# A change to a kernel

A Trainium2 kernel in raw Bass. Each change is traced through the code before it is run; then its result is given, and at the end why.

## The inputs

From the reference program:

~~~python
kernel_name = 'mk_gnn_ffn_d1_gnn_r8_8d9202'
~~~

The reference program's inputs, by name, type and shape:

~~~text
x: float32 [6250, 256]
src: int32 [206250]
dst: int32 [206250]
L0_gnn_W: float32 [256, 256]
L0_gnn_b: float32 [256]
L0_gnn_prelu_a: float32 [256]
L0_ffn_Wr: float32 [256, 8]
L0_ffn_br: float32 [8]
L0_ffn_W1: float32 [8, 256, 512]
L0_ffn_b1: float32 [8, 512]
L0_ffn_W2: float32 [8, 512, 256]
L0_ffn_b2: float32 [8, 256]
L0_ffn_gamma: float32 [256]
L0_ffn_beta: float32 [256]
~~~

## The kernel

This version passes the check below. Parts that the changes do not touch are left out, as marked.

~~~python
from contextlib import ExitStack
import concourse.bass as bass
from concourse import mybir
ALU = mybir.AluOpType
ACT = mybir.ActivationFunctionType
AXX = mybir.AxisListType.X
F32 = mybir.dt.float32
F32R = mybir.dt.float32r
BF16 = mybir.dt.bfloat16
I32 = mybir.dt.int32
U32 = mybir.dt.uint32
ds = bass.ds
P = 128
# ... lines 14 to 16 left out
GN = 8
GROUPS = P // GN
CPG = 3
WINDOWS = ((0, 6), (2, 8), (5, 8))
ROWS = GROUPS * CPG
STEPS = 4
SG = GROUPS // STEPS
SC = SG * CPG
SEGS = 2
# ... lines 26 to 35 left out
def gnn_ffn_kernel(nc, a, out, E):
    x, src, dst, pairs = a["x"], a["src"], a["dst"], a["pairs"]
    N, D = out.shape
    NX, _, F = a["W1"].shape
    T = -(-N // P)
    REST = N - (T - 1) * P
    KD, KF = D // P, F // P
    COLS = edge_columns(E)
    EDGES = P * COLS
    KEYS = GN * T
# ... lines 46 to 49 left out
    WIN = [(lo * T, hi * T) for lo, hi in WINDOWS]
    WIN_AT = [sum(hi - lo for lo, hi in WIN[:j]) * SG for j in range(CPG + 1)]
    HSTEPS = COLS // SC
    SEG = COLS // SEGS
# ... lines 54 to 56 left out
    NRANGE = COLS // RANGE
    BATCH = P * U
    MAXB = -(-EDGES // BATCH) + 1
    BIG = float(EDGES)
# ... lines 61 to 66 stand in the diff
    assert HSTEPS % 2 == 0 and STEPS % 2 == 0 and KEYS <= 512 and MID <= 256
    assert WIN[0][0] == 0 and WIN[1][1] == WIN[2][1] == KEYS and WIN[1][0] <= WIN[0][1]
    x1_dram = nc.dram_tensor("x1_dram", (T * P, D), F32, kind="Internal").ap()
    starts_dram = nc.dram_tensor("starts_dram", (T, GROUPS), I32, kind="Internal").ap()
    h_table = nc.dram_tensor("h_table", (T * P, 2 * D), F32, kind="Internal").ap()
    with ExitStack() as ctx:
        def sb(name, shape, dt=F32):
            return ctx.enter_context(nc.sbuf_tensor(name, shape, dt))
        def sem(name):
            return ctx.enter_context(nc.semaphore(name))
# ... lines 77 to 79 left out
        iota = sb("iota", [P, P])
        iota_src = sb("iota_src", [P, P, SC], BF16)
        iota_key = sb("iota_key", [P, KEYS, SG], BF16)
        order = sb("order", [ROWS, ROWS], BF16)
        ones = sb("ones", [P, P])
# ... lines 85 to 95 left out
        below = sb("below", [P, 4 * GROUPS + 1])
        before = sb("before", [T, T])
# ... lines 98 to 101 left out
        unsorted = sb("unsorted", [P, 1])
        overfull = sb("overfull", [P, SEGS])
        deg_sb = sb("deg_sb", [P, T])
        cum = sb("cum", [T, 4 * GROUPS + 1])
        total = sb("total", [T, GROUPS])
        width = sb("width", [T, 5, GROUPS])
        lost = sb("lost", [T, 4])
# ... lines 109 to 119 left out
        hot_win = [[hot_key[:, k, WIN_AT[j]:WIN_AT[j + 1]].rearrange("p (n c) -> p n c", c=SG) for j in range(CPG)] for k in range(2)]
        hot_blk = [hot_key[:, k, 0:T * SC].rearrange("p (n c) -> p n c", c=SC) for k in range(2)]
        hot_run = [hot_key[:, k, 0:3 * T * SC].rearrange("p (v n c) -> p v n c", v=3, c=SC) for k in range(2)]
        turned = sb("turned", [P, 2, 2, ROWS], BF16)
        xsum = sb("xsum", [P, T])
        neg_mean = sb("neg_mean", [P, T])
# ... lines 126 to 129 left out
        sd1 = sb("sd1", [P, T])
        rstd = sb("rstd", [P, T])
# ... lines 132 to 149 left out
        ADJ_AT = TAB_AT + T * 2 * D * WORD
        REGION_END = ADJ_AT + 2 * P * T * WORD
        assert nc.sbuf_base <= TAB_AT, (nc.sbuf_base, TAB_AT)
        def tenants(at, end=REGION_END):
# ... lines 154 to 164 left out
        room = tenants(ADJ_AT)
        adj = [room(f"adj{k}", [P, P * T], F32R) for k in range(2)]
        xs = tenants(ADJ_AT)("xs", [P, T, D])
        room = tenants(TAB_AT, ADJ_AT)
        dst_all = room("dst_all", [P, COLS + 1], I32)
        falls = room("falls", [P, COLS])
        ends = room("ends", [P, COLS])
        position = room("position", [P, COLS])
# ... lines 173 to 175 left out
        run_pos = room("run_pos", [P, SEGS, RUNS + 1], I32)
        run_int = [room(f"run_int{i}", [P, SEGS, RUNS], I32) for i in range(6)]
        run_val = room("run_val", [P, 4, RSTEPS * SC], BF16)
        low_i = room("low_i", [P, COLS], I32)
# ... lines 180 to 185 stand in the diff
        xn = [x1[:, 0, :], x1[:, 1, :], xin[:, 0, :], xin[:, 1, :]]
        xnT = zst
        room = tenants(ADJ_AT)
# ... lines 189 to 203 left out
        room = tenants(TAB_AT)
# ... lines 205 to 220 left out
        banks = [ctx.enter_context(nc.psum_tensor(f"bank{i}", [P, 512], F32)) for i in range(8)]
        h_ps, turn_ps, deg = banks[0:2], banks[2:4], banks[4]
        cum_ps, off_ps, flag_ps = banks[5], banks[6], banks[7]
        adj_ps, acc, zsum, rt_ps = banks[0:SG], banks[4:6], banks[6], banks[7]
        edge_ps = banks[7][:, 0:2 * ROWS]
        lim_ps = banks[0:2]
        table_ps = [banks[2][0:1, 128 * k:128 * k + T] for k in range(3)]
# ... lines 228 to 233 stand in the diff
        dve_pro = sem("dve_pro")
        xstat = sem("xstat")
        sd_made = sem("sd_made")
        xn_ready = sem("xn_ready")
        xn_turned = sem("xn_turned")
        xnT_ready = sem("xnT_ready")
        h_made = sem("h_made")
# ... lines 241 to 246 stand in the diff
        gen_hist = sem("gen_hist")
        cum_made = sem("cum_made")
        off_made = sem("off_made")
# ... lines 250 to 253 left out
        lo_made = sem("lo_made")
# ... lines 255 to 259 left out
        hot_ready = sem("hot_ready")
# ... lines 261 to 287 left out
        rt = sem("rt")
# ... lines 289 to 304 left out
        norm = sem("norm")
        pow_ready = sem("pow_ready")
# ... lines 307 to 325 stand in the diff
        def hold(eng, semaphore, value):
            eng.wait_ge(semaphore, value)
            eng.sem_inc(held, 1)
        def tile(buf, t):
            return buf[:, ds(t, 1), :].rearrange("p o d -> p (o d)")
# ... lines 331 to 343 left out
        def _(sp):
            sp.sem_inc(res_free, 2)
            sp.dma_start(dst_all[:, 0:COLS], dst[0:EDGES].rearrange("(p c) -> p c", p=P)).then_inc(edges_in, 16)
            with nc.allow_non_contiguous_dma(reason="the edge after each partition's last, once"):
                sp.dma_start(dst_all[:, COLS:COLS + 1], dst[COLS:COLS + EDGES].rearrange("(p c) -> p c", p=P)[:, 0:1]).then_inc(edges_in, 16)
            for i, (lo, hi) in enumerate(x_parts):
                sp.dma_start(xs[:, lo:hi, :], x[lo * P:hi * P, :].rearrange("(t p) d -> p t d", p=P)).then_inc(x_in[i], 16)
            sp.dma_start(W[:, :, :], a["W"].rearrange("(k p) n -> p k n", p=P)).then_inc(weights_in, 16)
            sp.dma_start(Wr[:, :, :], a["Wr"].rearrange("(k p) n -> p k n", p=P)).then_inc(weights_in, 16)
            sp.dma_start(br[:, :], a["br"].rearrange("(o n) -> o n", o=1)).then_inc(weights_in, 16)
            for buf, name in ((bias_bc, "b"), (slope_bc, "prelu_a"), (gamma_bc, "gamma"), (beta_bc, "beta")):
                sp.dma_start(buf[:, :], a[name].rearrange("(o n) -> o n", o=1).to_broadcast([P, D])).then_inc(weights_in, 16)
            sp.wait_ge(dve_pro, STARTS)
# ... lines 357 to 360 left out
            with sp.If(is_dense(sp)):
                def load_edges(d, k):
                    hold(sp, raw_free, d + 1)
                    for g in range(GROUPS):
                        e = nc.s_assert_within(sp.value_load(starts_row[0:1, ds(d * GROUPS + g, 1)]), 0, EDGES,
                                               skip_runtime_bounds_check_because="counts of edges sum to at most all of them")
                        sp.dma_start(raw[g * CPG:(g + 1) * CPG, k, :, :].rearrange("j p s -> j (p s)"),
                                     pairs[ds(e, P * CPG), :].rearrange("(j p) s -> j (p s)", j=CPG)).then_inc(raw_in[k], 16)
# ... lines 369 to 372 left out
            with sp.Else():
                sp.wait_ge(lo_made, T + 2)
# ... lines 375 to 377 left out
                with sp.Fori(0, T) as d:
                    start, n, first = block_edges(sp, d)
                    with sp.Fori(0, n) as j:
                        b = first + j
                        at = nc.s_assert_within(start + j * BATCH, 0, EDGES, skip_runtime_bounds_check_because="a block's last batch starts before its last edge")
                        def edges(t, lo, hi):
                            return t[ds(at, BATCH)].rearrange("(p u) -> p u", u=U)[:, lo:hi]
                        for h, (lo, hi) in enumerate(PARTS):
                            sp.wait_ge(slot_free, b * U + hi)
                            sp.dma_start(src_ix[h][:, :], edges(src, lo, hi)).then_inc(src_in[h], 16)
# ... lines 388 to 391 left out
            sp.wait_ge(rt, ROUTE_IX)
            chosen = [sp.value_load(route_ix[0:1, k:k + 1], min_val=0, max_val=NX - 1) for k in range(TOP_K)]
            for k, e in enumerate(chosen):
                sp.dma_start(W1e[:, k, :, :], a["W1"][ds(e, 1), :, :].rearrange("e (k p) f -> p (e k) f", p=P)).then_inc(w1_in, 16)
                with nc.allow_non_contiguous_dma(reason="512 biases, once"):
                    sp.dma_start(b1e[:, k, :], a["b1"][ds(e, 1), :].rearrange("e (k p) -> p (e k)", p=P)).then_inc(w1_in, 16)
            for k, e in enumerate(chosen):
                sp.dma_start(W2e[:, k, :, :], a["W2"][ds(e, 1), :, :].rearrange("e (k p) d -> p (e k) d", p=P)).then_inc(w2_in, 16)
                sp.dma_start(b2e[:, k, :], a["b2"][ds(e, 1), :].to_broadcast([P, D])).then_inc(w2_in, 16)
            def store(t, kk, n):
                sp.wait_ge(done, t * 2 + (2 * GT * 2 + 2))
                sp.dma_start(out[ds(t * P, n), :], res[0:n, kk, :]).then_inc(res_stored, 16)
# ... lines 404 to 408 left out
            store(T - 1, 0, REST)
        @block.gpsimd
# ... lines 411 to 418 stand in the diff
                                          (row_i[:, :], [[0, 1]], 0, THIRD)):
                g.iota(buf, pattern, base=base, channel_multiplier=m, allow_small_or_imprecise_dtypes=True).then_inc(consts, 1)
            for buf, value in ((ident, 0.0), (order, 0.0), (ones, 1.0), (zero, 0.0), (before, 1.0), (below, 1.0), (eps, LN_EPS), (neg_half, -0.5)):
                g.memset(buf[:, :], value).then_inc(consts, 1)
            pool.wait_ge(consts, N_CONSTS - 6 - CPG)
            g.affine_select(out=ident[:, :], in_=ident[:, :], compare_op=ALU.not_equal, fill=1.0, base=0,
                            pattern=[[-1, P]], channel_multiplier=1).then_inc(consts, 1)
            g.affine_select(out=before[:, :], in_=before[:, :], compare_op=ALU.is_gt, fill=0.0, base=0,
                            pattern=[[1, T]], channel_multiplier=-1).then_inc(consts, 1)
            for j in range(CPG):
                cols = order[:, j * GROUPS:(j + 1) * GROUPS]
                g.affine_select(out=cols, in_=cols, compare_op=ALU.not_equal, fill=1.0, base=-j,
                                pattern=[[-CPG, GROUPS]], channel_multiplier=1).then_inc(consts, 1)
            for i, (n, node) in enumerate(((GROUPS + 1, 0), (GROUPS, WINDOWS[2][0]), (GROUPS, WINDOWS[0][1]), (GROUPS, WINDOWS[1][0]))):
                cols = below[:, i * GROUPS + min(i, 1):i * GROUPS + min(i, 1) + n]
                g.affine_select(out=cols, in_=cols, compare_op=ALU.is_gt, fill=0.0, base=node,
                                pattern=[[GN, n]], channel_multiplier=-1).then_inc(consts, 1)
            def load_tile(d, k):
                g.dma_start(xin[:, k, :], x[ds(d * P, P), :]).then_inc(tile_in[k], 16)
# ... lines 438 to 441 left out
            def add_bias(d):
                hold(pool, low_kept, d + 3)
                pool.wait_ge(epi, d * EPI + (EPI + 1))
                g.tensor_tensor(low_b[:, :], low[:, :], bias_bc[:, :], ALU.add).then_inc(low_biased, 1)
            def store_x1(d, k):
                hold(pool, epi, d * EPI + (2 * EPI + 4))
                g.dma_start(x1_dram[ds(d * P, P), :], x1[:, k, :]).then_inc(x1_stored[k], 16)
# ... lines 449 to 451 left out
            def add_z(d, k, n):
                hold(pool, zsum_done, d + 2)
                pool.wait_ge(epi, d * EPI + 3 * EPI)
                g.tensor_tensor(zacc[0:n, :], zacc[0:n, :], zst[0:n, k, :], ALU.add).then_inc(zsum_done, 1)
            with pool.If(is_dense(pool)):
                def ends(d, k, turn, ahead=True):
# ... lines 458 to 463 left out
                pool.wait_ge(lo_made, T + 2)
# ... lines 465 to 476 left out
            with pool.Else():
                pool.wait_ge(lo_made, T + 2)
                for buf, pattern, m in ((gpos, [[RANGE, NRANGE]], COLS), (block_node, [[P, T]], 0), (batch_starts, [[BATCH, MAXB]], 0)):
                    g.iota(buf[:, :], pattern, base=0, channel_multiplier=m, allow_small_or_imprecise_dtypes=True).then_inc(g_consts, 1)
                pool.wait_ge(table_ready, 1)
                pool.wait_ge(h_stored, 16)
                def gathers(d, nodes):
                    load_tile(d, 0)
                    _, n, first = block_edges(pool, d)
# ... lines 486 to 505 left out
            def prepare(gr, k, n, ahead):
                hold(pool, done, gr * (2 * GT) + 2 * GT)
                hold(pool, z_made, gr * GT + n)
                g.tensor_tensor(zb[:, k, 0:n, :], zf[:, k, 0:n, :], bc(b2w, n), ALU.add).then_inc(prep, 1)
                g.tensor_tensor(x1b[:, k, 0:n, :], x1f[:, k, 0:n, :], bc(beta_bc, n), ALU.add).then_inc(prep, 1)
# ... lines 511 to 513 left out
            def power(t):
                hold(pool, norm, t * NORM + 3 * NORM)
                g.tensor_tensor(rstdf[:, ds(t, 1)], vare[:, ds(t, 1)], neg_half[:, :], ALU.pow).then_inc(pow_ready, 1)
# ... lines 517 to 519 left out
            pool.wait_ge(rt, ROUTE_END)
# ... lines 521 to 535 left out
        def _(dve):
            v = nc.vector
            pro = [0]
            def step(ins):
                pro[0] += 1
                ins.then_inc(dve_pro, 1)
            def settled():
                dve.wait_ge(dve_pro, pro[0])
# ... lines 544 to 552 left out
            step(v.memset(runs[:, :, :], 0.0))
            step(v.memset(run_val[:, :, :], 0.0))
            step(v.tensor_tensor(ends[:, :], dst_all[:, 0:COLS], dst_all[:, 1:COLS + 1], ALU.is_lt))
# ... lines 556 to 567 stand in the diff
            for r in range(ROUNDS):
                for i in range(SEGS):
                    seg = slice(i * SEG, (i + 1) * SEG)
                    step(v.max(runs[:, i, r * 8:(r + 1) * 8], mark[r % 2][:, seg]))
# ... lines 572 to 597 left out
            v.tensor_copy(ident_r[:, :], ident[:, :]).then_inc(consts, 1)
            v.tensor_scalar(first_key[:, :], block_key[:, :], row_key[:, :], None, ALU.add).then_inc(decoded, 1)
            dve.wait_ge(runs_checked, 1)
            v.tensor_copy(runs_flag[:, :], flag_ps[0:1, 8:9]).then_inc(runs_flag_ready, 1)
            def one_hot(hot, numbers, values):
                n, c = hot.shape[1], hot.shape[2]
                return v.tensor_tensor(hot, numbers, values.rearrange("p (o c) -> p o c", o=1).to_broadcast([P, n, c]), ALU.is_equal)
            with dve.If(by_runs(dve)):
                def run_step(c, k):
                    cols = ds(c * SC, SC)
                    dve.wait_ge(counted, c + 1)
                    one_hot(hot_run[k][:, 2], iota_src[:, 0:T, :], run_val[:, 1, cols]).then_inc(run_hit, 1)
                    one_hot(hot_src[:, k, :, :], iota_src[:, :, :], run_val[:, 0, cols]).then_inc(ones_ready, 1)
                    dve.wait_ge(run_hit, c + 1)
                    for i in range(2):
                        v.tensor_tensor(hot_run[k][:, i], hot_run[k][:, 2],
                                        run_val[:, 2 + i, cols].rearrange("p (o c) -> p o c", o=1).to_broadcast([P, T, SC]), ALU.mult).then_inc(ones_ready, 1)
# ... lines 615 to 617 left out
            with dve.Else():
                def degree_step(c, k):
                    dve.wait_ge(counted, c + 1)
                    one_hot(hot_src[:, k, :, :], iota_src[:, :, :], low7[:, ds(c * SC, SC)]).then_inc(ones_ready, 1)
                    one_hot(hot_blk[k], iota_src[:, 0:T, :], high[:, ds(c * SC, SC)]).then_inc(ones_ready, 1)
                v.tensor_scalar(low_i[:, :], dst_all[:, 0:COLS], P - 1, None, ALU.bitwise_and).then_inc(gen_hist, 1)
                v.tensor_scalar(high_i[:, :], dst_all[:, 0:COLS], P.bit_length() - 1, None, ALU.logical_shift_right).then_inc(gen_hist, 1)
# ... lines 625 to 631 left out
            lo, hi = x_parts[-1]
# ... lines 633 to 643 left out
            step(v.tensor_copy(deg_sb[:, :], deg[:, 0:T]))
            settled()
            step(v.tensor_tensor(deg_sb[:, :], deg_sb[:, :], deg[:, T:2 * T], ALU.add))
            assert pro[0] == DEG
# ... lines 648 to 653 stand in the diff
            step(v.tensor_copy(total[:, :], cum[:, GROUPS:GROUPS + 1].to_broadcast([T, GROUPS])))
            for i, at in enumerate((1, GROUPS + 1, 2 * GROUPS + 1, 3 * GROUPS + 1)):
                step(v.tensor_tensor(width[:, i, :], cum[:, at:at + GROUPS], cum[:, 0:GROUPS], ALU.subtract))
            settled()
            step(v.scalar_tensor_tensor(out=width[:, 4, :], in0=width[:, 0, :], scalar=float(P), in1=width[:, 2, :], op0=ALU.min, op1=ALU.subtract))
            settled()
            for i, (w, most) in enumerate(((0, CPG * P), (1, 2 * P), (3, P), (4, 0))):
                step(v.tensor_scalar(width[:, w, :], width[:, w, :], float(most), None, ALU.is_gt, ALU.add, accum_out=lost[:, i:i + 1]))
            assert pro[0] == CUM
            dve.wait_ge(off_made, 1)
            step(v.tensor_tensor(starts[:, :], cum[:, 0:GROUPS], off_ps[0:T, 0:GROUPS], ALU.add))
# ... lines 665 to 692 stand in the diff
                dve.wait_ge(acc_ready, d + 1)
                dve.wait_ge(low_biased, d + 2)
                v.scalar_tensor_tensor(out=agg[:, :], in0=acc[k][:, 0:D], scalar=dinv[:, ds(d, 1)], in1=low_b[:, :],
                                       op0=ALU.mult, op1=ALU.add).then_inc(epi, 1)
                dve.wait_ge(epi, e + 1)
                v.scalar_tensor_tensor(out=neg[:, :], in0=agg[:, :], scalar=0.0, in1=slope_bc[:, :], op0=ALU.min, op1=ALU.mult).then_inc(epi, 1)
                dve.wait_ge(epi, e + 2)
                v.scalar_tensor_tensor(out=agg[:, :], in0=agg[:, :], scalar=0.0, in1=neg[:, :], op0=ALU.max, op1=ALU.add).then_inc(epi, 1)
            def x1_stats(d, k, alone, loaded):
# ... lines 702 to 705 left out
                v.tensor_tensor(x1[:, k, :], xin[:, k, :], agg[:, :], ALU.add).then_inc(epi, 1)
# ... lines 707 to 710 left out
            def x1_norm(d, k, alone):
                e = d * EPI + 2 * EPI
                hold(dve, sd2_made, d * 2 + 2)
                v.reciprocal(rstd[:, ds(d, 1)], sd[:, 0:1]).then_inc(epi, 1)
                dve.wait_ge(epi, e + 7)
                dve.wait_ge(zsum_done, d + (1 + alone))
                v.tensor_scalar(zst[:, k, :], x1[:, k, :], mvb[:, 0:1], rstd[:, ds(d, 1)], ALU.subtract, ALU.mult).then_inc(epi, 1)
            with dve.If(is_dense(dve)):
                def decode(b, k, loaded):
                    source, target = raw[:, k, :, 0], raw[:, k, :, 1]
                    dve.wait_ge(raw_in[k], loaded)
                    v.tensor_scalar(blk_i[:, :], source, P.bit_length() - 1, None, ALU.logical_shift_right).then_inc(decoded, 1)
                    dve.wait_ge(decoded, b * 4 + 2)
                    dve.wait_ge(edges_turned, b + 1)
                    v.scalar_tensor_tensor(out=place_row[:, :], in0=blk_i[:, :], scalar=float(-P), in1=source, op0=ALU.mult, op1=ALU.add).then_inc(decoded, 1)
                    v.scalar_tensor_tensor(out=wide[:, :], in0=target, scalar=float(T), in1=blk_i[:, :], op0=ALU.mult, op1=ALU.add).then_inc(decoded, 1)
# ... lines 727 to 733 stand in the diff
                    dve.wait_ge(bank_ready, b * (STEPS * SG) + (s + 1) * SG)
# ... lines 735 to 748 stand in the diff
                    if ends:
                        x1_sum(b - 2, k, 0)
                    hot_step(b, k, 3)
# ... lines 752 to 759 stand in the diff
                    rows_of(i * 2 + 3, 1, i + 1, 2)
                    rows_of(i * 2 + 4, 0, i + 2, 2)
                rows_of(T - 2, 1, (T - 2) // 2, 2)
                rows_of(T - 1, 0, (T - 1) // 2, 2, False)
                x1_norm(T - 3, 0, 0)
                for d in range(T - 2, T):
                    x1_sum(d, d % 2, 0)
# ... lines 767 to 772 stand in the diff
                    ins.then_inc(g_pro, 1)
                def gsettled():
# ... lines 775 to 814 left out
                with dve.Fori(0, T) as d:
                    _, n, first = block_edges(dve, d)
                    with dve.Fori(0, n) as j:
# ... lines 818 to 820 left out
                        v.tensor_scalar(dst_loc[:, :], dst_ix[:, :], block_node[:, ds(d, 1)], None, ALU.subtract).then_inc(loc_ready, 1)
                        dve.wait_ge(loc_ready, b + 1)
                        dve.sem_inc(dst_free, 1)
                        for u in range(U):
                            dve.wait_ge(slot_free, b * U + (u + 1))
                            v.tensor_scalar(onehot[:, u, :], iota[:, :], dst_loc[:, u:u + 1], None, ALU.is_equal).then_inc(onehot_ready, 1)
# ... lines 827 to 830 left out
            v.scalar_tensor_tensor(out=shift[:, :], in0=mean[:, :], scalar=-1.0, in1=rstd[:, :], op0=ALU.mult, op1=ALU.mult).then_inc(shift_ready, 1)
# ... lines 832 to 874 left out
            def split_z(g, k, n):
                for q in range(KD):
                    dve.wait_ge(zh_kept, g * KD + (KD + q + 1))
                    v.tensor_tensor(zTl[:, k, q, 0:n], zt_ps[q][:, 0:n], zTh[:, k, q, 0:n].bitcast(F32), ALU.subtract).then_inc(zl_kept, 1)
# ... lines 879 to 882 left out
            def out_stats(g, k, m):
# ... lines 884 to 888 left out
                v.tensor_tensor(pre[:, m, :], y_ps[(k * GT + m) % 2][:, 0:D], zb[:, k, m, :], ALU.add).then_inc(norm, 1)
# ... lines 890 to 894 left out
                v.tensor_scalar(vare[:, ds(t, 1)], mvf[:, m, 1:2], LN_EPS, None, ALU.add).then_inc(norm, 1)
            def out_end(g, k, m):
                t = g * GT + m
                v.scalar_tensor_tensor(out=pre[:, m, :], in0=pre[:, m, :], scalar=mvf[:, m, 0:1], in1=gamma_bc[:, :],
                                       op0=ALU.subtract, op1=ALU.mult).then_inc(done, 1)
# ... lines 900 to 903 left out
                v.scalar_tensor_tensor(out=res[:, (k * GT + m) % 2, :], in0=pre[:, m, :], scalar=rstdf[:, ds(t, 1)], in1=x1b[:, k, m, :],
                                       op0=ALU.mult, op1=ALU.add).then_inc(done, 1)
            def output(g, k, n):
                out_stats(g, k, 0)
                for m in range(1, n):
                    out_stats(g, k, m)
# ... lines 910 to 921 stand in the diff
            rsettled()
            rstep(v.scalar_tensor_tensor(out=b2w[:, :], in0=b2e[:, 1, :], scalar=wts[:, 1:2], in1=b2w[:, :],
                                         op0=ALU.mult, op1=ALU.add))
            assert rs[0] == ROUTE_END
# ... lines 926 to 937 left out
        def _(act):
            s = nc.scalar
            act.sem_inc(bank_kept, SG)
# ... lines 941 to 953 stand in the diff
                    xstep(s.activation(unused[:, t, :], xs[:, t, :], ACT.Copy, accum_out=xsum[:, t:t + 1]))
                xsettled()
                xstep(s.activation(neg_mean[:, lo:hi], xsum[:, lo:hi], ACT.Copy, scale=-1.0 / D))
                xsettled()
# ... lines 958 to 963 stand in the diff
            s.activation(sd1[:, :], xsq[:, :], ACT.Sqrt, scale=1.0 / D, bias=eps[:, :]).then_inc(sd_made, 1)
            act.wait_ge(dve_pro, DINV)
            def keep_xnT(t, k):
                act.wait_ge(xn_turned, t + 5)
                s.copy(xnT[:, k, :], turn_ps[k][:, 0:D]).then_inc(xnT_ready, 1)
            def keep_h(t, k):
# ... lines 970 to 981 stand in the diff
                s.activation(low[:, :], acc[k][:, D:2 * D], ACT.Copy, scale=dinv[:, ds(d, 1)]).then_inc(low_kept, 1)
            def deviation(d):
                act.wait_ge(epi, d * EPI + (2 * EPI + 6))
                s.copy(mean[:, ds(d, 1)], mvb[:, 0:1]).then_inc(sd2_made, 1)
                s.activation(sd[:, 0:1], mvb[:, 1:2], ACT.Sqrt, bias=eps[:, :]).then_inc(sd2_made, 1)
            with act.If(is_dense(act)):
                def keep_edges(b, k):
                    act.wait_ge(edges_turned, b + 2)
                    s.copy(turned[:, k, :, :].rearrange("p v r -> p (v r)"), edge_ps).then_inc(turned_kept, 1)
                def keep_counts(b, k, s_):
                    for j in range(SG):
                        act.wait_ge(bank_ready, b * (STEPS * SG) + (s_ * SG + j + 1 + 2 * SG))
                        at = (s_ * SG + j) * KEYS
                        s.copy(adj[k][:, at:at + KEYS], adj_ps[j][:, 0:KEYS]).then_inc(bank_kept, 1)
                def counts(b, k, ends, following=True):
                    if ends > 1:
                        deviation(b - 3)
                    if ends:
                        keep_low(b - 2, k)
                    for s_ in range(STEPS):
# ... lines 1002 to 1008 stand in the diff
                with act.Fori(0, (T - 5) // 2) as i:
                    counts(i * 2 + 3, 1, 2)
# ... lines 1011 to 1013 left out
                deviation(T - 3)
                for d in range(T - 2, T):
# ... lines 1016 to 1021 stand in the diff
            for i, (at, n) in enumerate(((4, NX), (13, NX), (20, TOP_K))):
                act.wait_ge(rt, at)
                s.activation(route[0:1, 10, 0:n], route[0:1, 9, 0:n], ACT.Exp).then_inc(rt_act, 1)
            def normalise_again(g, k, n, loaded):
# ... lines 1026 to 1028 left out
                for m in range(n):
                    t = g * GT + m
                    s.activation(zf[:, k, m, :], x1f[:, k, m, :], ACT.Identity, scale=rstd[:, ds(t, 1)], bias=shift[:, ds(t, 1)]).then_inc(z_made, 1)
            def keep_z(g, k, n):
                act.wait_ge(z_turned, g + 3)
                for q in range(KD):
                    s.copy(zTh[:, k, q, 0:n], zt_ps[q][:, 0:n]).then_inc(zh_kept, 1)
# ... lines 1036 to 1042 left out
                    act.wait_ge(gl_made, g * CF + (c + 1))
                    s.activation(gf[:, c % 2, 0:n], h1_ps[c % 4][:, 0:n], ACT.Gelu, bias=bias).then_inc(g_made, 1)
            act.wait_ge(shift_ready, 1)
# ... lines 1046 to 1051 stand in the diff
            act.wait_ge(rt, ROUTE_WTS)
            act.wait_ge(w2_in, 16 * 2 * TOP_K)
            for k in range(TOP_K):
                s.activation(W2e[:, k, :, :], W2e[:, k, :, :], ACT.Copy, scale=wts[:, k:k + 1]).then_inc(w_split, 1)
            act.wait_ge(w_split, 2 * TOP_K)
# ... lines 1057 to 1063 stand in the diff
                    gelus(i * 2 + (k + 1), 1 - k, GT * P, range(half))
                    normalise_again(i * 2 + (k + 2), k, GT, i * 16 + 32)
                    gelus(i * 2 + (k + 1), 1 - k, GT * P, range(half, CF))
                    keep_z(i * 2 + (k + 2), k, GT * P)
# ... lines 1068 to 1073 left out
        def _(pe):
            mm = nc.tensor.matmul
            pe.sem_inc(xn_turned, 4)
            pe.sem_inc(counted, 2)
            pe.sem_inc(bank_ready, 2 * SG)
            pe.sem_inc(slot_free, U)
            pe.sem_inc(edges_turned, 1)
# ... lines 1081 to 1086 stand in the diff
            last.then_inc(runs_checked, 1)
            mm(deg[:, 0:2 * T], zero[:, :], zero[:, 0:2 * T], start=True, stop=True)
# ... lines 1089 to 1099 left out
            with pe.Else():
                def count(c, k):
                    pe.wait_ge(ones_ready, c * 2 + 2)
                    for q in range(SC):
                        last = mm(deg[:, 0:T], hot_src[:, k, :, q], hot_blk[k][:, :, q], start=False, stop=True, skip_group_check=True)
                    last.then_inc(counted, 1)
                with pe.Fori(0, HSTEPS // 2) as i:
                    count(i * 2, 0)
# ... lines 1108 to 1120 stand in the diff
                    last = nc.tensor.transpose(turn_ps[m % 2][:, q * P:(q + 1) * P], xn[m][:, q * P:(q + 1) * P], ident[:, :])
                last.then_inc(xn_turned, 1)
            def make_h(t, k):
                pe.wait_ge(xnT_ready, t + 1)
                pe.wait_ge(lo_made, t + 1)
                for q in range(KD):
                    last = mm(h_ps[k][:, 0:D], xnT[:, k, q * P:(q + 1) * P], W[:, q, :], start=(q == 0), stop=(q == KD - 1))
# ... lines 1128 to 1143 stand in the diff
                    pe.wait_ge(decoded, b * 4 + 5)
                    if not first:
                        pe.wait_ge(turned_kept, b)
                    for i, row in enumerate((place_row, key_row)):
                        last = mm(edge_ps[:, i * ROWS:(i + 1) * ROWS], row[:, :], order[:, :], start=True, stop=True)
                    last.then_inc(edges_turned, 1)
                def count_edges(b, s):
                    kk = s % 2
                    pe.wait_ge(hot_ready, b * ((1 + CPG) * STEPS) + (1 + CPG) * (s + 1))
                    for g in range(SG):
                        pe.wait_ge(bank_kept, b * (STEPS * SG) + (s * SG + g + 1))
# ... lines 1155 to 1165 left out
                def window(d, k, following, after):
                    for s in range(STEPS):
                        if following:
                            count_edges(d + 1, s)
                        if s == 1 and after:
                            turn_edges(d + 2)
                        if s == 0:
# ... lines 1173 to 1179 stand in the diff
                        turn_edges(1)
                with pe.Fori(0, T // 2 - 1) as i:
                    for k in range(2):
                        window(i * 2 + k, k, True, True)
                window(T - 3, 0, True, True)
# ... lines 1185 to 1190 stand in the diff
                last.then_inc(lim_turned, 1)
                pe.wait_ge(g_pro, G_SPAN)
                for k, (col, mat) in enumerate(((0, ident), (3, ident), (3, before))):
# ... lines 1194 to 1196 left out
                with pe.Fori(0, T) as d:
                    _, n, first = block_edges(pe, d)
# ... lines 1199 to 1201 left out
                    with pe.Fori(0, n) as j:
                        b = first + j
                        for u in range(U):
                            pe.wait_ge(onehot_ready, b * U + (u + 1 + U))
                            pe.wait_ge(rows_in[u], (b + 1) * 16)
                            mm(acc[0][:, :], onehot[:, u, :], rows[:, u, :], start=False, stop=True, skip_group_check=True).then_inc(slot_free, 1)
                    pe.wait_ge(slot_free, (first + n + 1) * U)
# ... lines 1209 to 1213 left out
            pe.wait_ge(rt, 1)
# ... lines 1215 to 1217 left out
            def turn_z(g, k, n):
                pe.wait_ge(z_made, g * GT + n)
                pe.wait_ge(zh_kept, g * KD + KD)
                pe.wait_ge(zl_kept, g * KD + KD)
                for m in range(n):
                    for q in range(KD):
                        last = nc.tensor.transpose(zt_ps[q][:, m * P:(m + 1) * P], zf[:, k, m, q * P:(q + 1) * P], ident[:, :])
                last.then_inc(z_turned, 1)
# ... lines 1226 to 1231 stand in the diff
                        terms = [(w, z, q) for q in range(KD) for w, z in ((W1h, zTh), (W1h, zTl), (W1l, zTh))]
                        for i, (w, z, q) in enumerate(terms):
                            last = mm(h1_ps[c % 4][:, 0:n], w[:, e, q, f * P:(f + 1) * P], z[:, k, q, 0:n],
                                      start=(i == 0), stop=(i == len(terms) - 1))
                        last.then_inc(h1_made, 1)
            def output(g, k, n):
                pe.wait_ge(rt, ROUTE_END)
                pe.wait_ge(gl_made, g * CF + (CF + 2))
                for m in range(n):
                    pe.wait_ge(norm, (g * GT + m) * NORM + 1)
                    terms = [(x_, w, c) for c in range(CF) for x_, w in ((gh, W2h), (gh, W2l), (gl, W2h))]
                    for i, (x_, w, c) in enumerate(terms):
                        last = mm(y_ps[(k * GT + m) % 2][:, 0:D], x_[:, k, c, m * P:(m + 1) * P], w[:, c // KF, c % KF, :],
# ... lines 1245 to 1255 stand in the diff
                    turn_z(i * 2 + (k + 2), k, GT)
                    output(i * 2 + k, k, GT)
# ... lines 1258 to 1292 left out
~~~

## The check

Each version is built for the chip and then run in the instruction-level simulator with its race detector on. The run must end, and the outputs must be finite and agree with the reference within bounds. A version can fail by a data race, a semaphore race, a deadlock, NaN or inf, wrong values, a read of memory that it has not written, or a refusal by the build. The simulator fills memory that was never written with NaN and refuses most reads of bytes that still belong to an earlier tile.

## Change 1, to the kernel above

~~~diff
--- before.py
+++ after.py
@@ -61,6 +61,7 @@
     CAP = float(-(-N * CAPACITY_FACTOR // NX))
     GT = 3
     NG = (T - 1) // GT
+    LN_TAIL = T // 4 * 4 - 12
     CF = TOP_K * KF
     assert T % 4 == 1 and T == NG * GT + 1 and NG % 2 == 0
     assert T * P << POS_BITS < 1 << 24 and COLS % SEGS == 0 and SEG < 1 << (LOW_BITS + 8)
@@ -180,6 +181,7 @@
         high_i = room("high_i", [P, COLS], I32)
         low7 = room("low7", [P, COLS], BF16)
         high = room("high", [P, COLS], BF16)
+        unused_falls = room("unused_falls", [P, COLS], BF16)
         unused = room("unused", [P, T, D], BF16)
         xstats = room("xstats", [P, x_parts[-1][1] - x_parts[-1][0], 6])
         xmv = room("xmv", [P, x_parts[-1][1] - x_parts[-1][0], 2])
@@ -228,6 +230,7 @@
         zt_ps, h1_ps, y_ps = banks[0:2], banks[2:6], banks[6:8]
         held = sem("held")
         consts = sem("consts")
+        position_made = sem("position_made")
         x_in = [sem(f"x_in{i}") for i in range(len(x_parts))]
         edges_in = sem("edges_in")
         weights_in = sem("weights_in")
@@ -241,6 +244,7 @@
         ones_ready = sem("ones_ready")
         counted = sem("counted")
         deg_ready = sem("deg_ready")
+        unsorted_ready = sem("unsorted_ready")
         runs_checked = sem("runs_checked")
         runs_flag_ready = sem("runs_flag_ready")
         run_hit = sem("run_hit")
@@ -307,19 +311,19 @@
         done = sem("done")
         res_stored = sem("res_stored")
         res_free = sem("res_free")
-        N_CONSTS = 20 + CPG
+        N_CONSTS = 19 + CPG
         N_WEIGHTS = 16 * 7
         EPI = 8
         NORM = 4
         PREP = 2
         ROUTE_IX, ROUTE_W, ROUTE_WTS, ROUTE_W1, ROUTE_END = 18, 23, 24, 26, 29
-        MARKS = 9
+        FALLS, MARKS = 4, 8
         FOUND = MARKS + SEGS * (2 * ROUNDS - 1) + 2
         XSTAT = FOUND + 12 + 2 * (x_parts[-1][1] - x_parts[-1][0]) + 2
         DEG = XSTAT + 2
         DINV = DEG + 1
-        CUM = DINV + 11
-        RSTD = CUM + 2
+        RSTD = DINV + 1
+        CUM = RSTD + 11
         STARTS = CUM + 1
         G_LIM, G_SPAN = 9, 15
         block = ctx.enter_context(nc.Block())
@@ -411,8 +415,8 @@
         def _(pool):
             g = nc.gpsimd
             pool.sem_inc(x1_out, 2)
+            g.iota(position[:, :], [[0, SEGS], [1, SEG]], base=1, channel_multiplier=0, allow_small_or_imprecise_dtypes=True).then_inc(position_made, 1)
             for buf, pattern, base, m in ((iota[:, :], [[1, P]], 0, 0),
-                                          (position[:, :], [[0, SEGS], [1, SEG]], 1, 0),
                                           (iota_src[:, :, :], [[1, P], [0, SC]], 0, 0),
                                           (iota_key[:, :, :], [[1, KEYS], [0, SG]], -MID, 0),
                                           (block_key[:, :], [[-P * T, T]], 0, 0),
@@ -556,12 +560,12 @@
             step(v.tensor_tensor(falls[:, :], dst_all[:, 0:COLS], dst_all[:, 1:COLS + 1], ALU.is_gt))
             settled()
             step(v.memset(ends[:, :].rearrange("p (s c) -> p s c", s=SEGS)[:, :, SEG - 1:SEG], 1.0))
-            step(v.tensor_reduce(unsorted[:, :], falls[:, :], AXX, ALU.add))
-            dve.wait_ge(consts, N_CONSTS)
+            dve.wait_ge(position_made, 1)
             step(v.scalar_tensor_tensor(out=mark[1][:, :], in0=dst_all[:, 0:COLS], scalar=float(1 << POS_BITS), in1=position[:, :],
                                         op0=ALU.mult, op1=ALU.add))
             settled()
             step(v.tensor_tensor(mark[0][:, :], mark[1][:, :], ends[:, :], ALU.mult))
+            dve.wait_ge(consts, N_CONSTS)
             step(v.tensor_scalar(row_i[:, :], row_i[:, :], SHIFT, None, ALU.logical_shift_right))
             assert pro[0] == MARKS
             settled()
@@ -648,6 +652,15 @@
             dve.wait_ge(sd_made, 1)
             step(v.reciprocal(dinv[:, :], sd[:, :]))
             assert pro[0] == DINV
+            dve.wait_ge(sd_made, 2)
+            step(v.reciprocal(rstd[:, :], sd1[:, :]))
+            assert pro[0] == RSTD
+            settled()
+            def normalise(t, k):
+                dve.wait_ge(xn_turned, t + 1)
+                v.tensor_scalar(xn[k], tile(xs, t), neg_mean[:, ds(t, 1)], rstd[:, ds(t, 1)], ALU.add, ALU.mult).then_inc(xn_ready, 1)
+            for t in range(4):
+                normalise(t, t)
             dve.wait_ge(cum_made, 1)
             step(v.tensor_copy(cum[:, :], cum_ps[0:T, 0:4 * GROUPS + 1]))
             settled()
@@ -665,28 +678,23 @@
             assert pro[0] == STARTS
             v.tensor_copy(flag[:, :], flag_ps[0:1, 0:1]).then_inc(flag_ready, 1)
             dve.sem_inc(lo_made, 2)
-            dve.wait_ge(sd_made, 2)
-            step(v.reciprocal(rstd[:, :], sd1[:, :]))
-            assert pro[0] == RSTD
-            settled()
-            def normalise(t, k):
-                dve.wait_ge(xn_turned, t + 1)
-                v.tensor_scalar(xn[k], tile(xs, t), neg_mean[:, ds(t, 1)], rstd[:, ds(t, 1)], ALU.add, ALU.mult).then_inc(xn_ready, 1)
             def low_part(t, k):
                 dve.wait_ge(hi_made, t + 1)
                 v.scalar_tensor_tensor(out=tile(tab, t)[:, D:2 * D], in0=h_ps[k][:, 0:D], scalar=dinv[:, ds(t, 1)],
                                        in1=tile(tab, t)[:, 0:D].bitcast(F32), op0=ALU.mult, op1=ALU.subtract).then_inc(lo_made, 1)
-            for t in range(4):
-                normalise(t, t)
-            with dve.Fori(0, T // 4 - 1) as i:
+            with dve.Fori(0, LN_TAIL // 4) as i:
                 for m in range(4):
                     normalise(i * 4 + (m + 4), m)
                     low_part(i * 4 + m, m % 2)
-            normalise(T - 1, 0)
-            for t in range(T - 5, T):
-                low_part(t, t % 2)
-            dve.wait_ge(lo_made, T + 2)
-            dve.wait_ge(weights_in, N_WEIGHTS)
+            def last_tiles(between):
+                for t in range(LN_TAIL, T):
+                    if t + 4 < T:
+                        normalise(t + 4, t % 4)
+                    low_part(t, t % 2)
+                    if t in between:
+                        between[t]()
+                dve.wait_ge(lo_made, T + 2)
+                dve.wait_ge(weights_in, N_WEIGHTS)
             def x1_sum(d, k, alone):
                 e = d * EPI + 2 * EPI
                 dve.wait_ge(epi, e)
@@ -727,7 +735,7 @@
                     dve.wait_ge(decoded, b * 4 + 4)
                     dve.sem_inc(raw_free, 1)
                     v.tensor_scalar(key_row[:, :], wide[:, :], first_key[:, ds(b, 1)], float(MID), ALU.add, ALU.min).then_inc(decoded, 1)
-                def hot_step(b, k, s):
+                def source_rows(b, k, s):
                     kk = s % 2
                     if s == 0:
                         dve.wait_ge(turned_kept, b + 1)
@@ -735,14 +743,21 @@
                     v.tensor_tensor(hot_src[:, kk, :, :].rearrange("p n (j c) -> p n j c", j=CPG), iota_src[:, :, :].rearrange("p n (j c) -> p n j c", j=CPG),
                                     turned[:, k, 0, :].rearrange("p (o j g) -> p o j g", o=1, j=CPG)[:, :, :, s * SG:(s + 1) * SG].to_broadcast([P, P, CPG, SG]),
                                     ALU.is_equal).then_inc(hot_ready, 1)
-                    for j, (lo, hi) in enumerate(WIN):
-                        at = j * GROUPS + s * SG
-                        one_hot(hot_win[kk][j], iota_key[:, lo:hi, :], turned[:, k, 1, at:at + SG]).then_inc(hot_ready, 1)
-                def rows_of(b, k, turn, ends, following=True):
-                    hot_step(b, k, 0)
+                def key_rows(b, k, s, j):
+                    lo, hi = WIN[j]
+                    at = j * GROUPS + s * SG
+                    one_hot(hot_win[s % 2][j], iota_key[:, lo:hi, :], turned[:, k, 1, at:at + SG]).then_inc(hot_ready, 1)
+                def hot_step(b, k, s):
+                    source_rows(b, k, s)
+                    for j in range(CPG):
+                        key_rows(b, k, s, j)
+                def rows_of(b, k, turn, ends, following=True, begun=False):
+                    if not begun:
+                        hot_step(b, k, 0)
                     if following:
                         decode(b + 1, 1 - k, turn * PER + (k + 1) * PER)
-                    hot_step(b, k, 1)
+                    if not begun:
+                        hot_step(b, k, 1)
                     if ends > 1:
                         x1_norm(b - 3, 1 - k, 0)
                     hot_step(b, k, 2)
@@ -752,8 +767,14 @@
                     if ends:
                         x1_stats(b - 2, k, 0, turn * 16)
                 PER = 16 * GROUPS
-                decode(0, 0, PER)
-                rows_of(0, 0, 0, 0)
+                between = {LN_TAIL: lambda: decode(0, 0, PER)}
+                for s in range(2):
+                    at = LN_TAIL + 4 + s * (1 + CPG)
+                    between[at] = lambda s=s: source_rows(0, 0, s)
+                    for j in range(CPG):
+                        between[at + 1 + j] = lambda s=s, j=j: key_rows(0, 0, s, j)
+                last_tiles(between)
+                rows_of(0, 0, 0, 0, begun=True)
                 rows_of(1, 1, 0, 0)
                 rows_of(2, 0, 1, 1)
                 with dve.Fori(0, (T - 5) // 2) as i:
@@ -767,6 +788,7 @@
                     x1_stats(d, d % 2, 0, (d // 2 + 1) * 16)
                     x1_norm(d, d % 2, 0)
             with dve.Else():
+                last_tiles({})
                 gs = [0]
                 def gstep(ins):
                     gs[0] += 1
@@ -910,12 +932,12 @@
                     out_end(g, k, m - 1)
                 out_end(g, k, n - 1)
             split_z(0, 0, GT * P)
+            split_z(1, 1, GT * P)
             for k in range(TOP_K):
                 dve.wait_ge(w_split, k + 1)
                 rstep(v.tensor_tensor(W1l[:, k, :, :], W1e[:, k, :, :], W1h[:, k, :, :].bitcast(F32), ALU.subtract))
             assert rs[0] == ROUTE_W1 and TOP_K == 2
             split_g(0, 0, GT * P)
-            split_z(1, 1, GT * P)
             dve.wait_ge(w_split, 3 * TOP_K)
             rstep(v.tensor_tensor(W2l[:, :, :, :], W2e[:, :, :, :], W2h[:, :, :, :].bitcast(F32), ALU.subtract))
             rstep(v.tensor_scalar(b2w[:, :], b2e[:, 0, :], wts[:, 0:1], None, ALU.mult))
@@ -941,13 +963,14 @@
             act.sem_inc(low_kept, 2)
             act.sem_inc(zh_kept, KD)
             act.sem_inc(g_made, 8)
-            act.wait_ge(consts, N_CONSTS)
             xs_done = [0]
             def xstep(ins):
                 xs_done[0] += 1
                 ins.then_inc(xstat, 1)
             def xsettled():
                 act.wait_ge(xstat, xs_done[0])
+            act.wait_ge(dve_pro, FALLS)
+            s.activation(unused_falls[:, :], falls[:, :], ACT.Copy, accum_out=unsorted[:, :]).then_inc(unsorted_ready, 1)
             for i, (lo, hi) in enumerate(x_parts[:-1]):
                 act.wait_ge(x_in[i], 16)
                 for t in range(lo, hi):
@@ -958,6 +981,7 @@
                 for t in range(lo, hi):
                     xstep(s.activation(unused[:, t, :], xs[:, t, :], ACT.Square, bias=neg_mean[:, t:t + 1], accum_out=xsq[:, t:t + 1]))
             xsettled()
+            act.wait_ge(consts, N_CONSTS)
             act.wait_ge(dve_pro, DEG)
             s.activation(sd[:, :], deg_sb[:, :], ACT.Sqrt, bias=ones[:, 0:1]).then_inc(sd_made, 1)
             act.wait_ge(dve_pro, XSTAT)
@@ -970,12 +994,18 @@
                 act.wait_ge(h_made, t + 1)
                 s.activation(tile(tab, t)[:, 0:D], h_ps[k][:, 0:D], ACT.Copy, scale=dinv[:, ds(t, 1)]).then_inc(hi_made, 1)
             keep_xnT(0, 0)
-            with act.Fori(0, T // 4) as i:
+            with act.Fori(0, LN_TAIL // 4) as i:
                 for m in range(4):
                     keep_xnT(i * 4 + (m + 1), (m + 1) % 2)
                     keep_h(i * 4 + m, m % 2)
-            keep_h(T - 1, 0)
-            act.wait_ge(lo_made, T + 2)
+            def last_tiles(between=None):
+                for t in range(LN_TAIL, T):
+                    if t + 1 < T:
+                        keep_xnT(t + 1, (t + 1) % 2)
+                    keep_h(t, t % 2)
+                    if between is not None and t == LN_TAIL + 2:
+                        between()
+                act.wait_ge(lo_made, T + 2)
             def keep_low(d, k):
                 act.wait_ge(acc_ready, d + 1)
                 act.wait_ge(low_biased, d + 1)
@@ -1002,7 +1032,7 @@
                         keep_counts(b, k, s_)
                         if s_ == 1 and following:
                             keep_edges(b + 1, 1 - k)
-                keep_edges(0, 0)
+                last_tiles(lambda: keep_edges(0, 0))
                 counts(0, 0, 0)
                 counts(1, 1, 0)
                 counts(2, 0, 1)
@@ -1016,6 +1046,7 @@
                     keep_low(d, d % 2)
                     deviation(d)
             with act.Else():
+                last_tiles()
                 with act.Fori(0, T) as d:
                     keep_low(d, 0)
                     deviation(d)
@@ -1046,6 +1077,7 @@
             normalise_again(0, 0, GT, 16)
             normalise_again(1, 1, GT, 16)
             keep_z(0, 0, GT * P)
+            keep_z(1, 1, GT * P)
             act.wait_ge(w1_in, 16 * 2 * TOP_K)
             for k in range(TOP_K):
                 s.copy(W1h[:, k, :, :], W1e[:, k, :, :]).then_inc(w_split, 1)
@@ -1057,7 +1089,6 @@
             for k in range(TOP_K):
                 s.copy(W2h[:, k, :, :], W2e[:, k, :, :]).then_inc(w_split, 1)
             gelus(0, 0, GT * P, range(CF))
-            keep_z(1, 1, GT * P)
             half = CF // 2
             with act.Fori(0, NG // 2 - 1) as i:
                 for k in range(2):
@@ -1081,6 +1112,7 @@
             pe.sem_inc(z_turned, 2)
             pe.sem_inc(y_made, 2 * GT)
             pe.wait_ge(consts, N_CONSTS + 1)
+            pe.wait_ge(unsorted_ready, 1)
             pe.wait_ge(dve_pro, FOUND)
             for i, col in enumerate([unsorted[:, :]] + [overfull[:, i:i + 1] for i in range(SEGS)]):
                 last = mm(flag_ps[0:1, 8:9], col, ones[:, 0:1], start=(i == 0), stop=(i == SEGS))
@@ -1108,13 +1140,6 @@
                     count(i * 2 + 1, 1)
                 pe.wait_ge(counted, HSTEPS + 2)
             pe.sem_inc(deg_ready, 1)
-            pe.wait_ge(dve_pro, DEG)
-            mm(cum_ps[0:T, 0:4 * GROUPS + 1], deg_sb[:, :], below[:, :], start=True, stop=True).then_inc(cum_made, 1)
-            pe.wait_ge(dve_pro, CUM)
-            mm(flag_ps[0:1, 0:1], unsorted[:, :], ones[:, 0:1], start=True, stop=False)
-            for i in range(4):
-                mm(flag_ps[0:1, 0:1], lost[:, i:i + 1], ones[0:T, 0:1], start=False, stop=(i == 3))
-            mm(off_ps[0:T, 0:GROUPS], before[:, :], total[:, :], start=True, stop=True).then_inc(off_made, 1)
             def turn_x(t, m):
                 pe.wait_ge(xn_ready, t + 1)
                 for q in range(KD):
@@ -1128,16 +1153,28 @@
                 last.then_inc(h_made, 1)
             pe.wait_ge(weights_in, N_WEIGHTS)
             turn_x(0, 0)
-            with pe.Fori(0, T // 4) as i:
+            pe.wait_ge(dve_pro, DEG)
+            mm(cum_ps[0:T, 0:4 * GROUPS + 1], deg_sb[:, :], below[:, :], start=True, stop=True).then_inc(cum_made, 1)
+            pe.wait_ge(dve_pro, CUM)
+            mm(flag_ps[0:1, 0:1], unsorted[:, :], ones[:, 0:1], start=True, stop=False)
+            for i in range(4):
+                mm(flag_ps[0:1, 0:1], lost[:, i:i + 1], ones[0:T, 0:1], start=False, stop=(i == 3))
+            mm(off_ps[0:T, 0:GROUPS], before[:, :], total[:, :], start=True, stop=True).then_inc(off_made, 1)
+            with pe.Fori(0, LN_TAIL // 4) as i:
                 for m in range(4):
                     turn_x(i * 4 + (m + 1), (m + 1) % 4)
                     make_h(i * 4 + m, m % 2)
-            make_h(T - 1, 0)
+            def last_tiles(between=None):
+                for t in range(LN_TAIL, T):
+                    if t + 1 < T:
+                        turn_x(t + 1, (t + 1) % 4)
+                    make_h(t, t % 2)
+                    if between is not None and t == LN_TAIL + 2:
+                        between()
             def add_loop(d, k):
                 pe.wait_ge(low_kept, d + 1)
                 pe.wait_ge(epi, d * EPI + 1)
                 return mm(acc[k][:, :], ident_r[:, :], tile(tab, d), start=True, stop=True)
-            pe.wait_ge(lo_made, T + 2)
             pe.wait_ge(flag_ready, 1)
             with pe.If(is_dense(pe)):
                 def turn_edges(b, first=False):
@@ -1173,7 +1210,8 @@
                             pe.wait_ge(bank_kept, d * (STEPS * SG) + (STEPS * SG + SG))
                             add_loop(d, k)
                         add_rows(k, cuts[s], cuts[s + 1])
-                turn_edges(0, first=True)
+                last_tiles(lambda: turn_edges(0, first=True))
+                pe.wait_ge(lo_made, T + 2)
                 for s in range(STEPS):
                     count_edges(0, s)
                     if s == 1:
@@ -1185,6 +1223,8 @@
                 window(T - 2, 1, True, False)
                 window(T - 1, 0, False, False)
             with pe.Else():
+                last_tiles()
+                pe.wait_ge(lo_made, T + 2)
                 pe.wait_ge(g_pro, G_LIM)
                 for k in range(2):
                     last = nc.tensor.transpose(lim_ps[k][0:T, 0:P], lim[:, k, :], ident[:, :])
@@ -1226,6 +1266,7 @@
             def hidden(g, k, n):
                 pe.wait_ge(zl_kept, g * KD + 2 * KD)
                 for e in range(TOP_K):
+                    pe.wait_ge(rt, ROUTE_WTS + 1 + e)
                     for f in range(KF):
                         c = e * KF + f
                         pe.wait_ge(g_made, g * (2 * CF) + (2 * c + 2))
@@ -1245,11 +1286,10 @@
                                   start=(i == 0), stop=(i == len(terms) - 1))
                     last.then_inc(y_made, 1)
             turn_z(0, 0, GT)
+            turn_z(1, 1, GT)
             pe.wait_ge(rt, ROUTE_W)
             mm(rt_ps[:, 64:64 + TOP_K], ones[0:1, :], route[0:1, 11, 0:TOP_K], start=True, stop=True).then_inc(rt_pe, 1)
-            pe.wait_ge(rt, ROUTE_W1)
             hidden(0, 0, GT * P)
-            turn_z(1, 1, GT)
             with pe.Fori(0, NG // 2 - 1) as i:
                 for k in range(2):
                     hidden(i * 2 + (k + 1), 1 - k, GT * P)
~~~

### Trace

1. The diff, in its order.
- `LN_TAIL = T // 4 * 4 - 12`: loop split index.
- `unused_falls` [P, COLS] BF16 joins the TAB_AT room.
- Semaphores `position_made`, `unsorted_ready` are new.
- `N_CONSTS` 20+CPG becomes 19+CPG; `FALLS, MARKS = 4, 8`; RSTD moves before CUM.
- Pool: the `position` iota leaves `consts`.
- DVE: the `unsorted` reduce goes; the `consts` wait moves down.
- DVE: rstd and four `normalise` calls move before the `cum_made` wait.
- DVE: the loop ends at LN_TAIL; `last_tiles(between)` moves into the branches.
- DVE: `hot_step` splits into `source_rows`/`key_rows`; `begun` is added.
- DVE: `split_z(1, 1)` moves ahead of `W1l`.
- ACT: `falls` is summed into `unsorted`; the `consts` wait moves; `last_tiles` is added; `keep_z(1, 1)` moves ahead of `W1h`.
- PE: an `unsorted_ready` wait is added; the cum/flag/off matmuls follow `turn_x(0, 0)`; `last_tiles` is added; `hidden` waits on `rt` per expert; `turn_z(1, 1)` moves ahead of the `ROUTE_W` matmul.

2. Do the step counts agree? `memset runs` 1, `run_val` 2, `ends` 3, `falls` 4 = FALLS, if lines 544-552 hold no step. Then `ends` memset 5, `mark[1]` 6, `mark[0]` 7, `row_i` 8 = MARKS, which `assert pro[0] == MARKS` agrees with. RSTD = DINV+1 is the reciprocal. CUM is 1+1+4+1+4 = 11 further steps. STARTS is one more. The counts hold.

3. `unsorted` now comes from ACT: is it ready for both readers? The first PE reader follows `pe.wait_ge(unsorted_ready, 1)`, and the second comes later on the same queue. `falls` is read after `act.wait_ge(dve_pro, FALLS)`. The Copy takes no pointer scale or bias, so it needs no constant; the later Square's bias `neg_mean` is ACT's own, followed by `xsettled()`. `position` is covered by `dve.wait_ge(position_made, 1)`, and `row_i` still sits after the `consts` wait. Written before read in each case.

4. Can the moved cum matmuls block? PE does `turn_x(0, 0)`, which needs xn_ready 1. DVE makes that from `normalise(0, 0)` with xn_turned preset to 4, before it waits on `cum_made`. PE then needs DEG, already passed, and sends `cum_made`; DVE reaches CUM; PE sends `off_made`. ACT's `sd_made` 2 needs only XSTAT and DEG. No cycle. Banks 5, 6 and 7 carry these results, while turn_x uses banks 2-3.

5. The tail loops. T%4==1 and T = 3·NG+1 with NG even give T = 12j+1, so LN_TAIL = T-13, a multiple of 4. For T = 25: LN_TAIL 12, main loop 3 trips (t 0-11), tail t 12-24. `normalise` covers 16-24 there, `turn_x` 13-24, `low_part` 12-24. DVE's extras fall at t = 12, 16-19 and 20-23, all inside. PE's `turn_edges(0)` follows make_h(14) and wants decoded 5: `first_key` plus the four of `decode(0)` at t = 12. ACT's `keep_edges(0, 0)` after keep_h(14) wants edges_turned 2 (preset 1 plus one). DVE's source_rows at t = 16 wants turned_kept 1. At t = 13 to 16 DVE waits only for things PE and ACT issue in order. It closes, provided `raw_in[0]` arrives; SP's `load_edges` shows only a `raw_free` hold.

6. Does `edge_ps` in bank 7 meet the flag copy there? PE has `pe.wait_ge(flag_ready, 1)` before the branch, and flag_ready is attached to the DVE copy of `flag_ps`, so the read has finished. Where `raw`, `hot_src` and the hot keys lie relative to `xs` and `tab` is in left-out lines; nothing is concluded from it.

7. `hidden`: the old wait was ROUTE_W1 = 26. The new ones are ROUTE_WTS+1+e = 25 and 26. DVE's two `W1l` rsteps take rt to 25 and 26, each after `w_split` k+1. So W1h and W1l of expert e are ready, and this change closes.

8. The moved `turn_z(1, 1)` on PE. The new order is `turn_z(0, 0, GT)`, `turn_z(1, 1, GT)`, `pe.wait_ge(rt, ROUTE_W)`, the `rt_ps[:, 64:64 + TOP_K]` matmul with `.then_inc(rt_pe, 1)`, then `hidden(0, 0)`. With g = 1, turn_z waits for z_made 6, zh_kept 2·KD and zl_kept `g * KD + KD` = 2·KD. What raises zl_kept to 2·KD? Its preset is not printed. The passing order bounds it: turn_z(0) needs KD before any split_z can run (split_z(0) needs keep_z(0), which needs z_turned 3, which turn_z(0) supplies). So the preset is at least KD. `hidden(0)` waits for 2·KD to know that split_z(0) is done, which fits a preset of exactly KD, matching ACT's `act.sem_inc(zh_kept, KD)`. So turn_z(1) waits for DVE's split_z(0).

9. Where does DVE stand before split_z(0)? Immediately after split_z(0) and split_z(1) come the two `W1l` rsteps, then `assert rs[0] == ROUTE_W1`, which is 26. So 24 rsteps were issued earlier on DVE, all ahead of `split_z(0, 0, GT * P)`. Step 24 is ROUTE_WTS: ACT waits for it before using `scale=wts[:, k:k + 1]`. `wts` spans 128 partitions, and the only printed producer of such a broadcast is the PE matmul of `ones[0:1, :]` with `route[0:1, 11, ...]`, signalled by `rt_pe`. That matmul waits for ROUTE_W = 23. Step 24's own text is left out, but its input must be that PSUM result, so it must wait for this matmul's `rt_pe`.

10. Run it. DVE finishes rstep 23 and waits for the second `rt_pe`. PE finishes turn_z(0) and sits in turn_z(1) at zl_kept ≥ 2·KD. ACT completes keep_z(0), then waits for z_turned 4 in keep_z(1). DVE cannot reach split_z(0) without rstep 24; PE cannot reach the rt matmul without split_z(0). Neither can another engine supply either increment: split_z is DVE's and the matmul is PE's. The Trainium skill's architecture page says each engine has its own instruction stream and they synchronise only through semaphores, so a later matmul does not pass a blocked wait on PE. In the old order the rt matmul stood before turn_z(1), so the cycle is new.

11. Remaining: DVE's split_z(1) before `W1l` needs only keep_z(1) and turn_z(1), and ACT's moved keep_z(1) needs turn_z(1); neither alone makes a cycle. zt_ps (banks 0-1) and h1_ps (banks 2-5) are disjoint.

12. Weighing: the early reordering traces cleanly on printed lines, with buffer placement unseen. The router cycle between PE and DVE is met on every schedule and does not depend on data. The remaining doubt is the unprinted text of rstep 24 and the zl_kept preset. The forecast is a hang at turn_z(1, 1).

Verdict before the run: it deadlocks (chance of passing: 8 in 100).

### Result

The version deadlocked.

~~~text
DeadlockException: Deadlock detected!
simulate(): machine quiescent with 26 timeline(s) still parked — deadlock:
  core 0 I-1403: parked on SemWait { wait: SyncWait { sync_type: semaphore, id: 177, ant_name: Some("rt"), wait_mode: sem_ge_imm, wait_value: Some(29), wait_reg: None }, receive_overhead_ns: 8 }
  core 0 I-2910: parked on SemWait { wait: SyncWait { sync_type: semaphore, id: 178, ant_name: Some("rt_pe"), wait_mode: sem_ge_imm, wait_value: Some(2), wait_reg: None }, receive_overhead_ns: 7 }
  core 0 I-4203: parked on SemWait { wait: SyncWait { sync_type: semaphore, id: 188, ant_name: Some("z_turned"), wait_mode: sem_ge_imm, wait_value: Some(4), wait_reg: None }, receive_overhead_ns: 8 }
  core 0 I-5810: parked on SemWait { wait: SyncWait { sync_type: semaphore, id: 190, ant_name: Some("zl_kept"), wait_mode: sem_ge_imm, wait_value: Some(4), wait_reg: None }, receive_overhead_ns: 29 }
[cut]
~~~

## Trying a fix

Steps 8 to 10 found it. PE's moved `turn_z(1, 1, GT)` is parked at zl_kept 4, DVE at rt_pe 2, ACT at z_turned 4 and Pool at rt 29; the printed message is cut. PE must issue the router matmul first, keeping `turn_z(1, 1, GT)` ahead of `hidden`.

~~~diff
--- before.py
+++ after.py
@@ -1287,7 +1287,7 @@
                     last.then_inc(y_made, 1)
             turn_z(0, 0, GT)
-            turn_z(1, 1, GT)
             pe.wait_ge(rt, ROUTE_W)
             mm(rt_ps[:, 64:64 + TOP_K], ones[0:1, :], route[0:1, 11, 0:TOP_K], start=True, stop=True).then_inc(rt_pe, 1)
+            turn_z(1, 1, GT)
             hidden(0, 0, GT * P)
             with pe.Fori(0, NG // 2 - 1) as i:
~~~

The matmul supplies rt_pe 2, so DVE can pass step 24 and run `split_z(0, 0, GT * P)`, which supplies zl_kept 4. PE then turns the second group, ACT keeps it, and `split_z(1, 1, GT * P)` precedes `W1l`. No wait points back to a later PE instruction, and no count or buffer changes. A race hidden behind the deadlock, or one in left-out lines, is the remaining risk. Chance of passing: 88 in 100.

The patched version passed the check.

The pass confirms the order: with the router matmul issued first, the cycle is gone and no further fault showed in the simulator; the patched version was not run on a chip. The patch cures the fault and keeps the rest of the change. It gives up only turning the second group before that matmul; the turn still precedes `hidden(0, 0, GT * P)`, which it followed in the starting kernel.

## Why change 1 failed

A wait that stands ahead of an instruction on one queue must not need that instruction's own increment. The rule comes from the code's waits and the architecture page's account of one instruction stream per engine. Before the change, `turn_z(1, 1, GT)` followed the router matmul and `hidden(0, 0, GT * P)`, so its waits held back nothing that DVE's routing step 24 needed.

A chip would hang too: the Trainium skill's page on debugging hangs lists an unsatisfiable set of semaphore waits as a cause.

The trace in hindsight. Steps 8 to 10 decided it, with the right cause.

Step 4 is false where it says `sd_made` 2 "needs only XSTAT and DEG": ACT's queue also passes `act.wait_ge(consts, N_CONSTS)` and the `x_in` waits first. None of these depends on the moved matmuls, so its finding of no cycle stands.

Step 11's "neither alone makes a cycle" needs PE to turn the second group before `hidden(0, 0, GT * P)`, and DVE's move also needs ACT's `keep_z(1, 1, GT * P)` ahead of `gelus(0, 0, GT * P, range(CF))`. In the starting PE order either move by itself would close a cycle: `hidden` needs `W1l` and so `W1h`, while `keep_z(1, 1)` and `split_z(1, 1, GT * P)` need `turn_z(1, 1, GT)`. The patch keeps the order that both moves need.

Step 9 guessed the left-out text of routing step 24; the parked `rt_pe` wait supports the guess. Step 8's left-out preset of KD fits the run. For step 5's left-out `raw_in` path and step 6's unseen placement, the patched version keeps those hunks and passed the check.

To carry over. When a block is moved earlier on one engine's queue, take each wait in it and check that the engine supplying the increment does not first need, itself or through another engine, something this queue now issues after the block.
